# A change to a kernel

A Trainium2 kernel in raw Bass. Each change is traced through the code before it is run; then its result is given, and at the end why.

## The inputs

The reference program's inputs, by name, type and shape:

~~~text
x: float32 [4, 1024, 256]
ctx_1024: float32 [4, 77, 256]
mask_BxS2_bk0: bool [4, 77]
L0_attn_wq: float32 [1024, 256]
L0_attn_wk: float32 [1024, 256]
L0_attn_wv: float32 [1024, 256]
L0_attn_wo: float32 [256, 1024]
L0_xattn_Wq: float32 [256, 256]
L0_xattn_bq: float32 [256]
L0_xattn_Wkv: float32 [256, 512]
L0_xattn_bkv: float32 [512]
L0_xattn_Wo: float32 [256, 256]
L0_xattn_bo: float32 [256]
L0_ffn_w_red: float32 [256, 16]
L0_ffn_wg: float32 [8, 16]
L0_ffn_W1: float32 [8, 256, 512]
L0_ffn_b1: float32 [8, 512]
L0_ffn_W2: float32 [8, 512, 256]
L0_ffn_b2: float32 [8, 256]
L1_attn_W_qkv: float32 [256, 192]
L1_attn_b_qkv: float32 [192]
L1_attn_W_out: float32 [64, 256]
L1_attn_b_out: float32 [256]
L1_xattn_in_proj_weight: float32 [256, 768]
L1_xattn_in_proj_bias: float32 [768]
L1_xattn_out_proj_weight: float32 [256, 256]
L1_xattn_out_proj_bias: float32 [256]
L1_ffn_w_r: float32 [256, 1]
L1_ffn_b_r: float32 [1]
L1_ffn_W1: float32 [256, 1024]
L1_ffn_b1: float32 [1024]
L1_ffn_W2: float32 [1024, 256]
L1_ffn_b2: float32 [256]
~~~

## The kernel

This version passes the check below. Parts that the changes do not touch are left out, as marked.

~~~python
from contextlib import ExitStack
import concourse.bass as bass
from concourse import mybir
F32 = mybir.dt.float32
F32R = mybir.dt.float32r
ALU = mybir.AluOpType
ACT = mybir.ActivationFunctionType
AX = mybir.AxisListType
P = 128
D = 256
EPS = 1e-5
class Tally:
    def __init__(self, sems):
        self.sems = sems
        self.count = {}
# ... lines 16 to 18 left out
    def inc(self, name, n=1):
        self.count[name] = self.count.get(name, 0) + n
    def at(self, name, back=0):
        value = self.count.get(name, 0) - back
        if self.reg is not None and self.per.get(name, 0):
            assert value > 0 or self.mute, name
            return self.reg * self.per[name] + value
        return value
# ... lines 27 to 32 left out
        self.count = dict(start)
# ... lines 34 to 37 left out
        self.count = {k: start.get(k, 0) + trips * n for k, n in per.items()}
class Writer(Tally):
    def __init__(self, nc, eng, role, sems, weights=0):
        super().__init__(sems)
        self.nc, self.eng, self.role = nc, eng, role
        self.weights = weights
    def on(self, role):
        return self.role == role and not self.mute
    def wait(self, name, value):
        if isinstance(value, int) and value <= 0:
            return
        self.eng.wait_ge(self.sems[name], value)
    def waits(self, *pairs):
        pairs = [(name, value if isinstance(value, int) else self.eng.to_reg(value)) for name, value in pairs]
        if not all(isinstance(value, int) for _, value in pairs):
            self.eng.wait_ge(self.sems["w"], self.weights)
        for name, value in pairs:
            self.wait(name, value)
    def fixed(self, value):
        return value if isinstance(value, int) else self.eng.snap(value)
    def link(self, ins, name):
        if ins is not None:
            ins.then_inc(self.sems[name], 1)
        self.inc(name)
        if ins is not None:
            self.wait(name, self.at(name))
class Room:
    def __init__(self, nc, ctx, tag):
        self.nc, self.ctx, self.tag = nc, ctx, tag
        self.sems = []
# ... lines 68 to 71 left out
    def sb(self, name, shape, dt=F32):
        return self.ctx.enter_context(self.nc.sbuf_tensor(f"{self.tag}_{name}", shape, dt))
    def ps(self, name, shape, dt=F32):
        return self.ctx.enter_context(self.nc.psum_tensor(f"{self.tag}_{name}", shape, dt))
    def sem(self, name):
        self.sems.append(self.nc.alloc_semaphore(name=f"{self.tag}_{name}"))
        return self.sems[-1]
def make_identity(pool, tile, sem):
    pool.memset(tile[:, :], 0.0).then_inc(sem, 1)
    pool.wait_ge(sem, 1)
    pool.affine_select(out=tile[:, :], in_=tile[:, :], compare_op=ALU.not_equal, fill=1.0, base=0,
                       pattern=[[-1, P]], channel_multiplier=1).then_inc(sem, 1)
def layer0_self_attention(nc, x, wqT, wkT, wvT, woT, y):
    TOK = x.shape[0]
    HD = 64
    SEG = wqT.shape[1] // HD
    ROWS = SEG * HD
    GH = 4
    GT = GH * HD
    NG = TOK // GT
    KC = ROWS // P
    SCALE = HD ** -0.5
    RING = 4
    XB = 3
    with ExitStack() as ctx:
        m = Room(nc, ctx, "a")
        wq = m.sb("wq", [P, 2, SEG * HD])
        wk = m.sb("wk", [P, 2, SEG * HD])
# ... lines 100 to 126 stand in the diff
        mv = m.sb("mv", [P, 2, 2])
        rstd = m.sb("rstd", [P, 2, 2])
# ... lines 129 to 140 stand in the diff
            todo = [("T",)] + [("Q", c) for c in range(KC)] + [("K", c) for c in range(KC)] + \
                   [("V", tt, c2) for tt in range(2) for c2 in range(2)]
# ... lines 143 to 158 stand in the diff
                w.waits(("var", w.at("var")), ("mi", w.at("mi")))
                w.eng.dma_start(xg[:, bass.ds(slot, 1), :, :],
                                x[bass.ds(row, GT), :].rearrange("(t p) c -> p t c", p=P)).then_inc(sems["x"], 16)
# ... lines 162 to 168 stand in the diff
                if kind == "T":
                    w.wait("x", w.at("x"))
                    for cc in range(2):
                        for tt in range(2):
                            last = w.eng.transpose(psM[:, (2 * cc + tt) * P:(2 * cc + tt + 1) * P],
                                                   xs[:, tt, cc * P:(cc + 1) * P], ident[:, :])
                elif kind in "QK":
                    wt = wq if kind == "Q" else wk
                    c = what[1]
                    for cc in range(2):
                        last = w.eng.matmul(psM[:, 0:GT], wt[:, cc, c * P:(c + 1) * P], xT[:, cc, :],
                                            start=cc == 0, stop=cc == 1)
                elif kind == "V":
                    _, tt, c2 = what
# ... lines 183 to 191 stand in the diff
                        last = w.eng.matmul(psM[:, 0:D], oT[:, buf, c, :], wo[:, c, :], start=c == 0, stop=c == KC - 1)
                last.then_inc(sems["mi"], 1)
            w.inc("mi")
            if kind == "T":
                if w.on("scalar"):
                    w.wait("mi", w.at("mi"))
                    w.eng.activation(xT[:, :, :].rearrange("p a b -> p (a b)"), psM[:, :], ACT.Copy).then_inc(sems["md"], 1)
            elif kind in "QK":
                hi, lo = (qhi, qlo) if kind == "Q" else (khi, klo)
                c = what[1]
                src = psM[:, 0:GT].rearrange("p (h t) -> p h t", t=HD)
                def dst(t):
                    v = t[:, bass.ds(buf, 1), :, c * HD:(c + 1) * HD]
# ... lines 205 to 240 stand in the diff
                    w.wait("yo", w.at("yo"))
                    xr = xg[:, bass.ds(G % XB, 1), buf, :].rearrange("p a c -> p (a c)")
                    w.eng.tensor_tensor(res[:, buf, :], psM[:, 0:D], xr, ALU.add).then_inc(sems["md"], 1)
                    w.wait("md", w.at("md", -1))
                if w.on("vector"):
                    w.link(w.eng.bn_stats(bst[:, buf, :], res[:, buf, :]), "dv")
                    w.eng.memset(idle[:, :], 0.0)
                    w.eng.bn_aggr(mv[:, buf, :], bst[:, buf, :]).then_inc(sems["var"], 1)
# ... lines 249 to 262 stand in the diff
                w.eng.tensor_scalar(res[:, buf, :], res[:, buf, :], mv[:, buf, 0:1], rstd[:, buf, 1:2],
                                    ALU.subtract, ALU.mult).then_inc(sems["y"], 1)
            w.inc("y")
            if w.on("sync"):
                row = w.fixed(G * GT + buf * P)
                w.waits(("y", w.at("y")))
                w.eng.dma_start(y[bass.ds(row, P), :], res[:, buf, :]).then_inc(sems["yo"], 16)
            w.inc("yo", 16)
        def build(w, gbuf, j, b):
# ... lines 272 to 430 stand in the diff
                        load_x(w, G + 2)
        def walk(w):
            load_x(w, 0)
            misc(w, ("T",), 0, 0)
            load_x(w, 1)
            for kind in "QK":
                for c in range(KC):
                    misc(w, (kind, c), 0, 0)
            build(w, 0, 0, 0)
            build(w, 0, 1, 1)
            for tt in range(2):
# ... lines 442 to 457 stand in the diff
        def _(eng):
            for t, src in ((wq, wqT), (wk, wkT), (wv, wvT)):
                eng.dma_start(t[:, :, :], src.rearrange("(a p) o -> p a o", p=P)).then_inc(sems["w"], 16)
            eng.dma_start(wo[:, :, :], woT.rearrange("(c p) e -> p c e", p=P)).then_inc(sems["w"], 16)
            w = walk(Writer(nc, eng, "sync", sems, weights=64))
            w.wait("yo", w.at("yo"))
# ... lines 464 to 496 stand in the diff
    with ExitStack() as ctx:
        m = Room(nc, ctx, tag)
        came = m.sem("came")
        block = ctx.enter_context(nc.Block())
        @block.sync
        def _(eng):
            src = y.rearrange("(t p) c -> p t c", p=P)
            n = X.shape[1] // 4
            for i in range(4):
                eng.dma_start(X[:, i * n:(i + 1) * n, :], src[:, i * n:(i + 1) * n, :]).then_inc(came, 16)
            eng.wait_ge(came, 64)
def cross_attention(nc, tag, X, kv, w_q, b_q, w_k, b_k, w_v, b_v, w_o, b_o, mask):
    B, TK, _ = kv.shape
    NT = X.shape[1]
    TB = NT // B
    H, HD = 16, 16
    KP = 80
    NCH = H * KP // P
    HALF = H // 2
    SCALE = HD ** -0.5
    FAR = -1e30
    NW = 16 * (9 if mask is not None else 8)
    with ExitStack() as ctx:
        m = Room(nc, ctx, tag)
# ... lines 521 to 523 left out
        bv = m.sb("bv", [P, D])
        bo = m.sb("bo", [P, D])
        ident = m.sb("ident", [P, P])
# ... lines 527 to 530 left out
        kt = m.sb("kt", [P, 2, KP])
# ... lines 532 to 541 left out
        E = m.sb("E", [P, 2, H, KP])
        mx = m.sb("mx", [P, H])
        sm = m.sb("sm", [P, H])
        inv = m.sb("inv", [P, 2, H])
        pT = m.sb("pT", [P, NCH, P])
        oT = m.sb("oT", [P, 2, P])
        res = m.sb("res", [P, 2, D])
        bst = m.sb("bst", [P, 2, 6])
        mv = m.sb("mv", [P, 2, 2])
        rstd = m.sb("rstd", [P, 2, 2])
        mhalf = m.sb("mhalf", [P, 1])
        eps = m.sb("eps", [P, 1])
        idle = m.sb("idle", [1, 1])
        psQ = m.ps("psQ", [P, 2, 2, P])
        psS = m.ps("psS", [P, 4, 512])
        psP = m.ps("psP", [P, 2, 4, P])
        psO = m.ps("psO", [P, 2, D])
        names = ("cst", "cstv", "w", "cx", "ct", "cte", "kv", "kve", "vd", "dv", "xs", "tr", "xt", "q", "qe", "s",
                 "sa", "sb", "ex", "sm", "pn", "pt", "pe", "pv", "pve", "xb", "o", "var", "pl", "rstd", "y", "ph")
        sems = {n: m.sem(n) for n in names}
        block = ctx.enter_context(nc.Block())
        def prepare(w, b):
            if w.on("gpsimd"):
                w.waits(("ct", w.at("ct")))
                w.eng.dma_start(cx[0:TK, :], kv[bass.ds(b, 1), :, :].rearrange("b k c -> (b k) c")).then_inc(sems["cx"], 16)
# ... lines 567 to 574 left out
            if w.on("scalar"):
                w.wait("ct", w.at("ct"))
                w.wait("kv", w.at("kv"))
                w.eng.activation(cxT[:, :, :, :], psQ[:, 0, :, 0:KP].unsqueeze(2).to_broadcast([P, 2, HALF, KP]), ACT.Copy).then_inc(sems["cte"], 1)
            w.inc("cte")
            if w.on("tensor"):
# ... lines 581 to 585 left out
                for i in range(NCH // 2):
                    for cc in range(2):
                        rows = cxT[:, cc, :, :].rearrange("p h k -> p (h k)")[:, i * P:(i + 1) * P]
# ... lines 589 to 592 left out
            if w.on("vector"):
                w.wait("kv", w.at("kv"))
                w.wait("dv", w.at("dv"))
                w.wait("vd", w.at("vd"))
# ... lines 597 to 600 left out
                w.eng.tensor_tensor(vt[:, 4, :], psS[:, 2, 0:D], bv[:, :], ALU.add).then_inc(sems["kve"], 1)
                w.wait("kve", w.at("kve", -1))
                for hh in range(2):
# ... lines 604 to 606 left out
                    for i in range(NCH // 2):
                        w.eng.tensor_tensor(vall[:, bass.ds(b, 1), hh * 5 + i, :].rearrange("p b (h d) -> p (b h) d", d=HD),
                                            vt[:, i, hh * P:(hh + 1) * P].rearrange("p (h d) -> p h d", d=HD),
                                            vmask[:, i, :].unsqueeze(2).to_broadcast([P, HALF, HD]), ALU.mult)\
                            .then_inc(sems["vd"], 1)
# ... lines 612 to 651 left out
        def scores(w, t):
            b = t // TB
            if w.on("tensor"):
                w.wait("qe", w.at("qe"))
                w.wait("sa", w.at("sa"))
                for hh in range(2):
                    for g in range(2):
                        last = w.eng.matmul(psS[:, 2 * hh + g, 0:4 * KP], qT[:, hh, :],
                                            kblk[:, bass.ds(b, 1), hh, 4 * g:4 * g + 4, :].rearrange("p b h k -> p (b h k)"),
                                            start=True, stop=True)
                last.then_inc(sems["s"], 1)
            w.inc("s")
# ... lines 664 to 675 left out
                w.link(w.eng.tensor_reduce(mx[:, :], E[:, par, :, :], AX.X, ALU.max), "dv")
                w.eng.tensor_tensor(E[:, par, :, :], E[:, par, :, :], mx[:, :].unsqueeze(2).to_broadcast([P, H, KP]),
                                    ALU.subtract).then_inc(sems["sb"], 1)
# ... lines 679 to 690 left out
                w.link(w.eng.tensor_reduce(sm[:, :], E[:, par, :, :], AX.X, ALU.add), "dv")
# ... lines 692 to 707 left out
        def turn_p(w, i, par, later=1):
# ... lines 709 to 719 left out
                    last.then_inc(sems["ph"], 1)
# ... lines 721 to 736 left out
                last.then_inc(sems["pv"], 1)
# ... lines 738 to 758 left out
                w.link(w.eng.tensor_tensor(res[:, par, :], psO[:, 1, :], xb[:, :], ALU.add), "dv")
                w.link(w.eng.bn_stats(bst[:, par, :], res[:, par, :]), "dv")
                w.eng.memset(idle[:, :], 0.0)
                w.eng.bn_aggr(mv[:, par, :], bst[:, par, :]).then_inc(sems["var"], 1)
# ... lines 763 to 767 left out
                w.link(w.eng.tensor_tensor(rstd[:, par, 0:1], mv[:, par, 1:2], eps[:, :], ALU.add), "pl")
                w.eng.tensor_tensor(rstd[:, par, 1:2], rstd[:, par, 0:1], mhalf[:, :], ALU.pow).then_inc(sems["rstd"], 1)
# ... lines 770 to 778 left out
        def tile(w, t, par, left=3, first=False):
# ... lines 780 to 838 left out
        def _(eng):
            make_identity(eng, ident, sems["cst"])
            eng.memset(hmask[:, :], 1.0).then_inc(sems["cst"], 1)
            eng.memset(mhalf[:, :], -0.5).then_inc(sems["cst"], 1)
            eng.memset(eps[:, :], EPS).then_inc(sems["cst"], 1)
            eng.wait_ge(sems["cst"], 5)
            eng.affine_select(out=hmask[:, :], in_=hmask[:, :], compare_op=ALU.is_ge, fill=0.0, base=0,
                              pattern=[[-HD, HALF]], channel_multiplier=1).then_inc(sems["cst"], 1)
            eng.wait_ge(sems["cst"], 6)
            eng.affine_select(out=hmask[:, :], in_=hmask[:, :], compare_op=ALU.is_ge, fill=0.0, base=HD - 1,
                              pattern=[[HD, HALF]], channel_multiplier=-1).then_inc(sems["cst"], 1)
            eng.memset(vmask[:, :, :], 1.0).then_inc(sems["cst"], 1)
            eng.wait_ge(sems["cst"], 8)
            eng.affine_select(out=vmask[:, :, :], in_=vmask[:, :, :], compare_op=ALU.is_ge, fill=0.0, base=0,
                              pattern=[[P, NCH // 2], [-KP, HALF]], channel_multiplier=1).then_inc(sems["cst"], 1)
            eng.wait_ge(sems["cst"], 9)
            eng.affine_select(out=vmask[:, :, :], in_=vmask[:, :, :], compare_op=ALU.is_ge, fill=0.0, base=KP - 1,
                              pattern=[[-P, NCH // 2], [KP, HALF]], channel_multiplier=-1).then_inc(sems["cst"], 1)
            eng.wait_ge(sems["w"], NW)
            eng.wait_ge(sems["cstv"], 2)
# ... lines 859 to 861 left out
            eng.memset(cx[:, :], 0.0).then_inc(sems["cstv"], 1)
            eng.memset(mbias[:, :, :], FAR).then_inc(sems["cstv"], 1)
            eng.wait_ge(sems["cstv"], 2)
            eng.wait_ge(sems["w"], NW)
            if mask is not None:
                eng.tensor_scalar(mbias[:, :, 0:TK], mraw[:, :].bitcast(mybir.dt.uint8).rearrange("p (b k) -> p b k", k=TK), FAR, None, ALU.mult).then_inc(sems["cstv"], 1)
            else:
                eng.memset(mbias[:, :, 0:TK], 0.0).then_inc(sems["cstv"], 1)
            eng.tensor_scalar(bqs[:, :], bq[:, :], SCALE, None, ALU.mult).then_inc(sems["cstv"], 1)
            eng.wait_ge(sems["cstv"], 4)
            eng.wait_ge(sems["cst"], 10)
# ... lines 873 to 876 left out
            eng.wait_ge(sems["cstv"], 4)
# ... lines 878 to 881 left out
            eng.wait_ge(sems["cst"], 7)
            walk(Writer(nc, eng, "tensor", sems))
GELU = ACT.Gelu
def turn_tokens(nc, tag, X, xT):
    NT = X.shape[1]
    with ExitStack() as ctx:
        m = Room(nc, ctx, tag)
        ident = m.sb("ident", [P, P])
        xs = m.sb("xs", [P, 2, D])
        psT = m.ps("psT", [P, 2, 2, 256])
        sems = {n: m.sem(n) for n in ("cst", "xs", "tr", "xt")}
# ... lines 893 to 916 left out
            make_identity(eng, ident, sems["cst"])
# ... lines 918 to 925 left out
            eng.wait_ge(sems["cst"], 2)
            walk(Writer(nc, eng, "tensor", sems))
def expert_gates(nc, xT, w_red, wg, gates):
    NT = gates.shape[1]
    E, G = wg.shape
    TILES = 4
    with ExitStack() as ctx:
        m = Room(nc, ctx, "g")
        ident = m.sb("ident", [P, P])
# ... lines 935 to 938 left out
        half = m.sb("half", [E, 1])
# ... lines 940 to 943 left out
        mx = m.sb("mx", [P, NT])
# ... lines 945 to 947 left out
        first = m.sb("first", [P, E])
# ... lines 949 to 952 left out
        sems = {n: m.sem(n) for n in ("cst", "w", "nv", "np", "nt", "nte", "r", "re", "l", "le", "dv", "ex")}
# ... lines 954 to 991 left out
            make_identity(eng, ident, sems["cst"])
            eng.memset(half[:, :], 0.5).then_inc(sems["cst"], 1)
            for e in range(E):
                eng.memset(first[:, e:e + 1], float(E - e)).then_inc(sems["cst"], 1)
            eng.wait_ge(sems["cst"], 3 + E)
# ... lines 997 to 1004 left out
            eng.wait_ge(sems["dv"], 2)
# ... lines 1006 to 1008 left out
            eng.wait_ge(sems["cst"], 2)
# ... lines 1010 to 1025 left out
            w.link(eng.tensor_reduce(mx[:, :], lg[:, :, :], AX.X, ALU.max), "dv")
            eng.wait_ge(sems["cst"], 3 + E)
            w.link(eng.tensor_tensor(lg[:, :, :], lg[:, :, :], spread(mx), ALU.subtract), "dv")
            eng.wait_ge(sems["ex"], 1)
            w.link(eng.tensor_reduce(sm[:, :], ex[:, :, :], AX.X, ALU.add), "dv")
            w.link(eng.reciprocal(sc[:, :], sm[:, :]), "dv")
            w.link(eng.tensor_scalar(hit[:, :, :], lg[:, :, :], 0.0, None, ALU.is_equal), "dv")
            w.link(eng.tensor_tensor(hit[:, :, :], hit[:, :, :], first[:, :].unsqueeze(1).to_broadcast([P, NT, E]), ALU.mult), "dv")
            w.link(eng.tensor_reduce(hm[:, :], hit[:, :, :], AX.X, ALU.max), "dv")
            w.link(eng.tensor_tensor(hit[:, :, :], hit[:, :, :], spread(hm), ALU.is_equal), "dv")
            w.link(eng.tensor_tensor(gates[:, :, :], hit[:, :, :], spread(sc), ALU.mult), "dv")
def choose_tokens(nc, xT, w_r, b_r, scratch, keep, gates):
    NT = gates.shape[1]
    B = scratch.shape[0]
    S = scratch.shape[1]
    TB = NT // B
# ... lines 1042 to 1047 left out
        rows = m.sb("rows", [P, B, S])
# ... lines 1049 to 1051 left out
        sems = {n: m.sem(n) for n in ("w", "r", "re", "out", "back", "cnt")}
# ... lines 1053 to 1089 left out
def chosen_mlp(nc, X, xT, chosen, W1, b1, W2, b2, out):
    _, H = W1.shape
    NT = X.shape[1]
    HC = H // P
    NG = NT // 4
# ... lines 1095 to 1106 left out
        mv = m.sb("mv", [P, 2, 2])
        rstd = m.sb("rstd", [P, 2, 2])
        mhalf = m.sb("mhalf", [P, 1])
        eps = m.sb("eps", [P, 1])
        idle = m.sb("idle", [1, 1])
        psH = m.ps("psH", [P, 4, 512])
        psO = m.ps("psO", [P, 4, 512])
        sems = {n: m.sem(n) for n in ("cst", "cstv", "w", "h", "he", "o", "oe", "dv", "var", "pl", "rstd", "y", "st")}
# ... lines 1115 to 1130 left out
        def normed(w, t, par, later=0):
# ... lines 1132 to 1143 left out
        def down(w, g, par, later, first=False):
# ... lines 1145 to 1166 left out
                    w.eng.bn_aggr(mv[:, b, :], bst[:, b, :]).then_inc(sems["var"], 1)
# ... lines 1168 to 1173 left out
                    w.link(w.eng.tensor_tensor(rstd[:, b, 0:1], mv[:, b, 1:2], eps[:, :], ALU.add), "pl")
                    w.eng.tensor_tensor(rstd[:, b, 1:2], rstd[:, b, 0:1], mhalf[:, :], ALU.pow).then_inc(sems["rstd"], 1)
# ... lines 1176 to 1203 left out
            eng.memset(mhalf[:, :], -0.5).then_inc(sems["cst"], 1)
            eng.memset(eps[:, :], EPS).then_inc(sems["cst"], 1)
            eng.wait_ge(sems["cst"], 2)
# ... lines 1207 to 1209 left out
            eng.tensor_scalar(f[:, :], chosen[:, :, 0], -1.0, 2.0, ALU.mult, ALU.add).then_inc(sems["cstv"], 1)
            eng.wait_ge(sems["cstv"], 1)
# ... lines 1212 to 1222 left out
def layer1_self_attention(nc, X, xT, w_qkv, b_qkv, w_out, b_out, B):
    NT = X.shape[1]
    TB = NT // B
    S = TB * P
    HD = w_out.shape[0]
    KC = S // P
# ... lines 1229 to 1321 left out
        def max_tile(w, u):
            k = bank(w)
            if w.on("tensor"):
                w.wait("pxr", w.at("pxr", 1 if u else 0))
                w.eng.matmul(psX[:, k, :], qA[:, (u // 2) * P:(u // 2 + 1) * P], kA[:, (u % 2) * 512:(u % 2 + 1) * 512],
                             start=True, stop=True).then_inc(sems["px"], 1)
            w.inc("px")
            if w.on("vector"):
                w.wait("px", w.at("px"))
                w.eng.tensor_reduce(mxs[:, u // 2, u % 2:u % 2 + 1], psX[:, k, :], AX.X, ALU.max).then_inc(sems["pxr"], 1)
            w.inc("pxr")
# ... lines 1333 to 1355 left out
        def scores(w, kc):
            n = w.count.get("e", 0) % RING
            if w.on("tensor"):
                if kc == 0:
                    w.wait("pxr", w.at("pxr"))
                w.wait("e", w.at("e", RING - 2))
                for a, q in ((0, 0), (0, 1), (1, 0), (1, 1)):
                    kt, qt = (kB, qB) if a else (kA, qA)
                    last = w.eng.matmul(psS[:, n + q, :], kt[:, kc * P:(kc + 1) * P], qt[:, q * 512:(q + 1) * 512],
                                        start=a == 0, stop=a == 1)
                    if a:
                        last.then_inc(sems["s"], 1)
            for q in range(2):
                w.inc("s")
                if w.on("scalar"):
                    w.wait("s", w.at("s"))
                    w.wait("pv", w.at("e", RING - 1))
                    w.eng.activation(pr[:, n + q, :], psS[:, n + q, :], ACT.Exp, scale=SCALE).then_inc(sems["e"], 1)
                w.inc("e")
        def values(w, kc):
            for q in range(2):
                n = w.count.get("pv", 0) % RING
                if w.on("tensor"):
                    w.wait("nm", w.at("nm"))
                    w.wait("e", w.at("pv", -1))
                    w.eng.matmul(psO[:, q, :], vd[:, kc, :], pr[:, n, :],
                                 start=kc == 0, stop=kc == KC - 1).then_inc(sems["pv"], 1)
                w.inc("pv")
        def divide(w):
            if w.on("scalar"):
                w.wait("pv", w.at("pv"))
                w.wait("ot", w.at("ot"))
                w.eng.activation(oU[:, :, :], psO[:, :, :], ACT.Copy).then_inc(sems["nm"], 1)
            w.inc("nm")
            if w.on("vector"):
                w.wait("nm", w.at("nm"))
                w.link(w.eng.transpose(turned[:, :], oU[HD:P, :, :].rearrange("p a b -> p (a b)")), "dv")
                w.link(w.eng.reciprocal(inv[:, :], turned[:, 0:S:32]), "dv")
                w.link(w.eng.transpose(rec[:, :], inv[:, :].unsqueeze(2).to_broadcast([HD, 32, 32])), "dv")
                w.wait("px", w.at("px"))
                w.eng.tensor_tensor(oT[:, :], oU[0:HD, :, :].rearrange("p a b -> p (a b)"), rec[:, :], ALU.mult)\
                    .then_inc(sems["ot"], 1)
            else:
                w.inc("dv", 3)
            w.inc("ot")
# ... lines 1401 to 1522 left out
def route_tokens(nc, gates, score, pos, rows):
    NT, E = gates.shape[1], gates.shape[2]
    NJ = rows.shape[1]
# ... lines 1526 to 1598 left out
def sort_tokens(nc, X, pos, xs):
    NT = X.shape[1]
    NJ = xs.shape[0] // P
# ... lines 1602 to 1655 left out
def expert_mlps(nc, xs, rows, W1, b1, W2, b2, os):
    E, _, H = W1.shape
    NJ = rows.shape[1]
# ... lines 1659 to 1887 left out
def two_layers(nc, a, out):
    B, TK, _ = a["ctx"].shape
    TOK = a["x"].shape[0]
    NT = TOK // P
    E = a["L0_ffn_W1"].shape[0]
# ... lines 1893 to 1950 left out
~~~

## The check

Each version is built for the chip and then run in the instruction-level simulator with its race detector on. The run must end, and the outputs must be finite and agree with the reference within bounds. A version can fail by a data race, a semaphore race, a deadlock, NaN or inf, wrong values, a read of memory that it has not written, or a refusal by the build. The simulator fills memory that was never written with NaN and refuses most reads of bytes that still belong to an earlier tile. The race detector takes semaphore waits and drains, with what follows from them, as order. Queue order serves between TensorE's matmuls and transposes, except in the row-tile case below; on another engine it does not order a compute instruction's write after an earlier compute instruction's read, whatever the distance. It also counts as data races, when nothing orders them, two engines on one PSUM bank and 32-partition quadrant, reads included; two matmuls from different row tiles of one tiling mode into one bank and quadrant; and two Pool instructions in which different Q7 cores both read or both write the same 16 partitions, the cores being counted from each operand's start partition. A wait on an engine's compute instruction covers its earlier compute instructions. Most reads of SBUF or PSUM bytes last written under another tensor's name are refused, padding included.

## Change 1, to the kernel above

~~~diff
--- before.py
+++ after.py
@@ -100,27 +100,25 @@
         wv = m.sb("wv", [P, 2, SEG * HD])
         wo = m.sb("wo", [P, KC, D])
         ident = m.sb("ident", [P, P])
-        rowmask = m.sb("rowmask", [16, KC, P], mybir.dt.bfloat16)
+        ones = m.sb("ones", [P, HD])
         xs = m.sb("xs", [P, 2, D])
         xg = m.sb("xg", [P, XB, 2, D])
         xT = m.sb("xT", [P, 2, GT])
         qhi, qlo, khi, klo = (m.sb(n, [P, 2, GH, 512], F32R) for n in ("qhi", "qlo", "khi", "klo"))
-        vghi, vglo = (m.sb(n, [P, 2, 2 * 512], F32R) for n in ("vghi", "vglo"))
+        vg = m.sb("vg", [P, 2, 2 * 512])
         qA = m.sb("qA", [P, 2, ROWS], F32R)
         qB = m.sb("qB", [P, 2, ROWS], F32R)
         kA = m.sb("kA", [P, 2, ROWS], F32R)
         kB = m.sb("kB", [P, 2, ROWS], F32R)
-        vhi = m.sb("vhi", [P, 2, KC, 2 * HD], F32R)
-        vlo = m.sb("vlo", [P, 2, KC, HD], F32R)
-        pr = m.sb("pr", [P, 2, 512])
-        plo = m.sb("plo", [P, RING, 512], F32R)
-        phi = m.sb("phi", [P, RING, 512], F32R)
-        mxs = m.sb("mxs", [P, KC, 2])
-        mall = m.sb("mall", [P, KC])
-        m16 = m.sb("m16", [P, 2 * KC], F32R)
-        oU = m.sb("oU", [P, 2, 512])
-        rec = m.sb("rec", [HD, 2, 512])
-        inv = m.sb("inv", [HD, ROWS // 32])
+        vd = m.sb("vd", [P, 2, KC, HD])
+        pr = m.sb("pr", [P, RING, ROWS])
+        total = m.sb("total", [P, 2, ROWS])
+        nmax = m.sb("nmax", [P, KC])
+        m16 = m.sb("m16", [P, KC, 2], F32R)
+        oU = m.sb("oU", [P, 512])
+        turned = m.sb("turned", [P, 512])
+        rec = m.sb("rec", [P, 512])
+        inv = m.sb("inv", [P, 512 // 32])
         oT = m.sb("oT", [P, 2, KC, P])
         res = m.sb("res", [P, 2, D])
         bst = m.sb("bst", [P, 2, 6])
@@ -129,12 +127,12 @@
         mhalf = m.sb("mhalf", [P, 1])
         eps = m.sb("eps", [P, 1])
         idle = m.sb("idle", [1, 1])
-        psS = m.ps("psS", [P, 2, 512])
-        psO = m.ps("psO", [P, 2, 512])
+        psS = m.ps("psS", [P, 2, 2, 512])
         psX = m.ps("psX", [P, 2, 512])
+        psO = m.ps("psO", [P, 512])
         psM = m.ps("psM", [P, 512])
-        names = ("cst", "cstv", "w", "x", "mi", "md", "ch", "ba0", "ba1", "bb0", "bb1", "bv", "mx", "mxr", "m16", "s", "e", "ph", "lo",
-                 "pv", "nm", "ot", "var", "pl", "rstd", "y", "yo", "dv")
+        names = ("cst", "cstv", "w", "x", "mi", "md", "ch", "b0", "b1", "bv", "mx", "mxr", "m16", "mt", "mb", "s", "e",
+                 "ad", "pv", "nm", "ot", "var", "pl", "rstd", "y", "yo", "dv")
         sems = {n: m.sem(n) for n in names}
         block = ctx.enter_context(nc.Block())
         def task_list():
@@ -143,16 +141,16 @@
             slots = {}
             for j in range(GH):
                 for kc in range(KC):
-                    if kc == 6:
-                        slots[j, kc] = ("M",)
-                    elif kc == 3 and j % 2 == 0:
+                    if kc == 2:
+                        slots[j, kc] = ("S",)
+                    elif kc == 5 and j % 2 == 0:
                         slots[j, kc] = ("O",)
-                    elif (j, kc) >= (0, 1) and todo:
+                    elif todo:
                         slots[j, kc] = todo.pop(0)
             assert not todo
             return slots
         SLOTS = task_list()
-        XPLAN = {1: 3, 2: 3, 3: 3, 4: 3, 5: 4}
+        XPLAN = {1: 1, 2: 1, 3: 1, 4: 2, 5: 2, 6: 1}
         def load_x(w, g):
             if w.on("sync"):
                 row, slot = w.fixed(g % NG * GT), w.fixed(g % XB)
@@ -162,7 +160,7 @@
                 w.eng.dma_start(xs[:, :, :], x[bass.ds(row, GT), :].rearrange("(t p) c -> p t c", p=P))\
                     .then_inc(sems["x"], 16)
             w.inc("x", 32)
-        def misc(w, what, G, buf):
+        def misc(w, what, G, buf, more=True):
             kind = what[0]
             if w.on("tensor"):
                 w.wait("md", w.at("md"))
@@ -183,9 +181,11 @@
                     for cc in range(2):
                         last = w.eng.matmul(psM[:, :], xT[:, cc, tt * P:(tt + 1) * P],
                                             wv[:, cc, c2 * 512:(c2 + 1) * 512], start=cc == 0, stop=cc == 1)
-                elif kind == "M":
-                    w.wait("m16", w.at("m16"))
-                    last = w.eng.transpose(psM[0:16, 0:P], m16[:, :].bitcast(F32), ident[:, :])
+                elif kind == "S":
+                    w.wait("ad", w.at("ad", 1 if more else 0))
+                    for q in range(2):
+                        last = w.eng.matmul(psM[q * HD:(q + 1) * HD, :], ones[:, :], total[:, buf, q * 512:(q + 1) * 512],
+                                            start=True, stop=True)
                 elif kind == "O":
                     w.wait("ot", w.at("ot"))
                     for c in range(KC):
@@ -205,36 +205,27 @@
                     return v.rearrange("p b h t -> p (b h) t")
                 if w.on("scalar"):
                     if what == ("Q", 0):
-                        for n in ("ba0", "ba1", "bb0", "bb1"):
+                        for n in ("b0", "b1"):
                             w.wait(n, w.at(n))
                     w.wait("mi", w.at("mi"))
                     w.eng.activation(dst(hi), src, ACT.Copy).then_inc(sems["ch"], 1)
                 w.inc("ch")
                 if w.on("vector"):
                     if what == ("Q", 0):
-                        for n in ("ba0", "ba1", "bb0", "bb1"):
+                        for n in ("b0", "b1"):
                             w.wait(n, w.at(n))
                     w.wait("ch", w.at("ch"))
                     w.eng.tensor_tensor(dst(lo), src, dst(hi).bitcast(F32), ALU.subtract).then_inc(sems["md"], 1)
             elif kind == "V":
                 _, tt, c2 = what
-                part = slice(c2 * 512, (c2 + 1) * 512)
                 if w.on("scalar"):
                     w.wait("bv", w.at("bv"))
                     w.wait("mi", w.at("mi"))
-                    w.eng.activation(vghi[:, tt, part], psM[:, :], ACT.Copy).then_inc(sems["ch"], 1)
-                w.inc("ch")
-                if w.on("vector"):
-                    w.wait("bv", w.at("bv"))
-                    w.wait("ch", w.at("ch"))
-                    w.eng.tensor_tensor(vglo[:, tt, part], psM[:, :], vghi[:, tt, part].bitcast(F32), ALU.subtract)\
-                        .then_inc(sems["md"], 1)
-            elif kind == "M":
+                    w.eng.activation(vg[:, tt, c2 * 512:(c2 + 1) * 512], psM[:, :], ACT.Copy).then_inc(sems["md"], 1)
+            elif kind == "S":
                 if w.on("vector"):
                     w.wait("mi", w.at("mi"))
-                    w.eng.tensor_tensor(qB[HD:HD + 16, buf, :].rearrange("p (b t) -> p b t", t=P),
-                                        psM[0:16, 0:P].unsqueeze(1).to_broadcast([16, KC, P]),
-                                        rowmask[:, :, :], ALU.mult).then_inc(sems["md"], 1)
+                    w.eng.transpose(turned[:, :], psM[:, :]).then_inc(sems["md"], 1)
             elif kind == "O":
                 if w.on("vector"):
                     w.wait("mi", w.at("mi"))
@@ -249,14 +240,15 @@
                 else:
                     w.inc("dv")
                 w.inc("var")
-                if w.on("gpsimd"):
-                    w.wait("var", w.at("var"))
-                    w.link(w.eng.tensor_tensor(rstd[:, buf, 0:1], mv[:, buf, 1:2], eps[:, :], ALU.add), "pl")
-                    w.eng.tensor_tensor(rstd[:, buf, 1:2], rstd[:, buf, 0:1], mhalf[:, :], ALU.pow).then_inc(sems["rstd"], 1)
-                else:
-                    w.inc("pl")
-                w.inc("rstd")
             w.inc("md")
+        def root(w, buf):
+            if w.on("gpsimd"):
+                w.wait("var", w.at("var"))
+                w.link(w.eng.tensor_tensor(rstd[:, buf, 0:1], mv[:, buf, 1:2], eps[:, :], ALU.add), "pl")
+                w.eng.tensor_tensor(rstd[:, buf, 1:2], rstd[:, buf, 0:1], mhalf[:, :], ALU.pow).then_inc(sems["rstd"], 1)
+            else:
+                w.inc("pl")
+            w.inc("rstd")
         def norm_out(w, G, buf):
             if w.on("vector"):
                 w.wait("rstd", w.at("rstd"))
@@ -272,159 +264,166 @@
             if w.on("sync"):
                 gbuf = w.fixed(gbuf)
                 w.waits(("md", w.at("md")), ("s", w.at("s")))
-                for t, rows, src in ((qA, 0, qhi), (qA, HD, qhi), (kA, 0, khi), (kA, HD, klo)):
+                for t, rows, src in ((qA, 0, qhi), (kA, 0, khi), (qA, HD, qhi), (kB, HD, khi), (kA, HD, klo), (qB, HD, qlo)):
                     for par in range(2):
                         w.eng.dma_start(t[rows:rows + HD, b, par * 512:(par + 1) * 512].bitcast(F32),
-                                        src[par * HD:(par + 1) * HD, bass.ds(gbuf, 1), j, :].bitcast(F32)).then_inc(sems[f"ba{b}"], 16)
-                for t, src in ((qB, qlo), (kB, khi)):
-                    for par in range(2):
-                        w.eng.dma_start(t[0:HD, b, par * 512:(par + 1) * 512].bitcast(F32),
-                                        src[par * HD:(par + 1) * HD, bass.ds(gbuf, 1), j, :].bitcast(F32)).then_inc(sems[f"bb{b}"], 16)
-            w.inc(f"ba{b}", 8 * 16)
-            w.inc(f"bb{b}", 4 * 16)
+                                        src[par * HD:(par + 1) * HD, bass.ds(gbuf, 1), j, :].bitcast(F32)).then_inc(sems[f"b{b}"], 16)
+            w.inc(f"b{b}", 12 * 16)
         def build_v(w, j, b):
             if w.on("sync"):
-                w.waits(("md", w.at("md")), ("pv", w.at("pv")))
+                w.waits(("md", w.at("md")), ("pv", w.at("pv", 2)))
                 tt, half = j // 2, j % 2
-                for to, src in ((vhi, vghi), (vlo, vglo)):
-                    for c2 in range(2):
-                        w.eng.dma_start(to[c2 * HD:(c2 + 1) * HD, b, :, 0:HD].bitcast(F32),
-                                        src[half * HD:(half + 1) * HD, tt, c2 * 512:(c2 + 1) * 512]
-                                        .rearrange("p (k d) -> p k d", d=HD).bitcast(F32)).then_inc(sems["bv"], 16)
-            w.inc("bv", 4 * 16)
-        def max_tile(w, u, b):
+                for c2 in range(2):
+                    w.eng.dma_start(vd[c2 * HD:(c2 + 1) * HD, b, :, :],
+                                    vg[half * HD:(half + 1) * HD, tt, c2 * 512:(c2 + 1) * 512]
+                                    .rearrange("p (k d) -> p k d", d=HD)).then_inc(sems["bv"], 16)
+            w.inc("bv", 2 * 16)
+        def max_pair(w, u, b):
             if w.on("tensor"):
                 if u == 0:
-                    w.wait(f"ba{b}", w.at(f"ba{b}"))
-                w.wait("mxr", w.at("mxr", 1))
-                w.eng.matmul(psX[:, u % 2, :], qA[:, b, (u // 2) * P:(u // 2 + 1) * P], kA[:, b, (u % 2) * 512:(u % 2 + 1) * 512],
-                             start=True, stop=True).then_inc(sems["mx"], 1)
+                    w.wait(f"b{b}", w.at(f"b{b}"))
+                    w.wait("mb", w.at("mb"))
+                w.wait("mxr", w.at("mxr"))
+                cols = slice(u * P, (u + 1) * P)
+                w.eng.matmul(psX[:, 0, :], qA[0:HD, b, cols], kA[0:HD, b, 0:512], start=True, stop=True)
+                w.eng.matmul(psX[:, 1, :], qA[HD:P, b, cols], kB[HD:P, b, 512:1024], start=True, stop=True)\
+                    .then_inc(sems["mx"], 1)
             w.inc("mx")
             if w.on("vector"):
                 w.wait("mx", w.at("mx"))
-                w.eng.tensor_reduce(mxs[:, u // 2, u % 2:u % 2 + 1], psX[:, u % 2, :], AX.X, ALU.max).then_inc(sems["mxr"], 1)
+                w.eng.tensor_reduce(nmax[:, u:u + 1], psX[:, :, :].rearrange("p a b -> p (a b)"), AX.X, ALU.max, negate=True)\
+                    .then_inc(sems["mxr"], 1)
             w.inc("mxr")
         def max_rows(w):
             if w.on("vector"):
                 w.wait("mxr", w.at("mxr"))
-                w.link(w.eng.tensor_reduce(mall[:, :], mxs[:, :, :], AX.X, ALU.max), "dv")
-                w.link(w.eng.tensor_scalar(m16[:, 0:KC], mall[:, :], -1.0, None, ALU.mult), "dv")
-                w.eng.scalar_tensor_tensor(out=m16[:, KC:2 * KC], in0=mall[:, :], scalar=-1.0,
-                                           in1=m16[:, 0:KC].bitcast(F32), op0=ALU.mult, op1=ALU.subtract)\
-                    .then_inc(sems["m16"], 1)
+                w.link(w.eng.tensor_copy(m16[:, :, 0], nmax[:, :]), "dv")
+                w.eng.tensor_tensor(m16[:, :, 1], nmax[:, :], m16[:, :, 0].bitcast(F32), ALU.subtract).then_inc(sems["m16"], 1)
             else:
-                w.inc("dv", 2)
+                w.inc("dv")
             w.inc("m16")
+        def max_turned(w, b):
+            if w.on("tensor"):
+                w.wait("m16", w.at("m16"))
+                for u in range(KC):
+                    last = w.eng.transpose(psX[0:2, u // 4, (u % 4) * P:(u % 4 + 1) * P], m16[:, u, :].bitcast(F32), ident[:, :])
+                last.then_inc(sems["mt"], 1)
+            w.inc("mt")
+            if w.on("scalar"):
+                w.wait("mt", w.at("mt"))
+                w.eng.activation(qB[0:2, b, :], psX[0:2, :, :].rearrange("p a b -> p (a b)"), ACT.Copy).then_inc(sems["mb"], 1)
+            w.inc("mb")
         def scores(w, kc, b):
+            half = kc % 2
             if w.on("tensor"):
                 if kc == 0:
-                    w.wait(f"bb{b}", w.at(f"bb{b}"))
-                    w.wait("md", w.at("md"))
-                w.wait("e", w.at("e"))
+                    w.wait(f"b{b}", w.at(f"b{b}"))
+                    w.wait("mb", w.at("mb"))
+                w.wait("e", w.at("e", 1))
                 for a, q in ((0, 0), (0, 1), (1, 0), (1, 1)):
                     kt, qt = (kB, qB) if a else (kA, qA)
-                    last = w.eng.matmul(psS[:, q, :], kt[:, b, kc * P:(kc + 1) * P], qt[:, b, q * 512:(q + 1) * 512],
+                    last = w.eng.matmul(psS[:, half, q, :], kt[:, b, kc * P:(kc + 1) * P], qt[:, b, q * 512:(q + 1) * 512],
                                         start=a == 0, stop=a == 1)
-                    if a:
-                        last.then_inc(sems["s"], 1)
-            n = self_ring(w)
-            for q in range(2):
-                w.inc("s")
-                if w.on("scalar"):
-                    w.wait("s", w.at("s"))
-                    w.wait("lo", w.at("e", 1))
-                    w.eng.activation(pr[:, q, :], psS[:, q, :], ACT.Exp, scale=SCALE).then_inc(sems["e"], 1)
-                    w.wait("e", w.at("e", -1))
-                    w.wait("pv", w.at("e", RING - 1))
-                    w.eng.activation(phi[:, n + q, :], pr[:, q, :], ACT.Copy).then_inc(sems["ph"], 1)
-                w.inc("e")
-                w.inc("ph")
-        def low_parts(w):
-            for q in range(2):
-                n = (w.count["ph"] - 2 + q) % RING
-                if w.on("gpsimd"):
-                    w.wait("ph", w.at("ph", 1 - q))
-                    w.eng.tensor_tensor(plo[:, n, :], pr[:, q, :], phi[:, n, :].bitcast(F32),
-                                        ALU.subtract).then_inc(sems["lo"], 1)
-                w.inc("lo")
-        def self_ring(w):
-            return w.count.get("e", 0) % RING
-        def values_high(w, kc, b):
+                last.then_inc(sems["s"], 1)
+            w.inc("s")
+            n = w.count.get("e", 0) % RING
+            if w.on("scalar"):
+                w.wait("s", w.at("s"))
+                w.wait("pv", w.at("e", RING - 1))
+                w.wait("ad", w.at("ad", 1 if kc in (2, 3, 4) else 2))
+                w.eng.activation(pr[:, n, :], psS[:, half, :, :].rearrange("p a b -> p (a b)"), ACT.Exp, scale=SCALE)\
+                    .then_inc(sems["e"], 1)
+            w.inc("e")
+        def add_up(w, kc, buf):
+            if kc == 0:
+                return
+            n = (w.count["pv"] - 1) % RING
+            if w.on("gpsimd"):
+                w.wait("e", w.at("pv"))
+                if kc == 1:
+                    w.wait("ot", w.at("ot"))
+                else:
+                    w.wait("ad", w.at("ad"))
+                first = pr[:, (n - 1) % RING, :] if kc == 1 else total[:, buf, :]
+                w.eng.tensor_tensor(total[:, buf, :], first, pr[:, n, :], ALU.add).then_inc(sems["ad"], 1)
+            w.inc("ad")
+        def values(w, kc, b):
+            n = w.count.get("pv", 0) % RING
             if w.on("tensor"):
                 if kc == 0:
                     w.wait("bv", w.at("bv"))
                     w.wait("nm", w.at("nm"))
+                w.wait("e", w.at("pv", -1))
                 for q in range(2):
-                    n = (w.count.get("pv", 0) + q) % RING
-                    w.wait("ph", w.at("pv", -1 - q))
-                    w.eng.matmul(psO[:, q, :], vhi[:, b, kc, :], phi[:, n, :], start=kc == 0, stop=False)
-                    w.eng.matmul(psO[0:HD, q, :], vlo[:, b, kc, :], phi[:, n, :], start=False, stop=False)
-        def values_low(w, kc, b):
-            for q in range(2):
-                n = w.count.get("pv", 0) % RING
-                if w.on("tensor"):
-                    w.wait("lo", w.at("pv", -1))
-                    w.eng.matmul(psO[:, q, :], vhi[:, b, kc, :], plo[:, n, :],
-                                 start=False, stop=kc == KC - 1).then_inc(sems["pv"], 1)
-                w.inc("pv")
-        def divide(w, j):
+                    last = w.eng.matmul(psO[q * HD:(q + 1) * HD, :], vd[:, b, kc, :], pr[:, n, q * 512:(q + 1) * 512],
+                                        start=kc == 0, stop=kc == KC - 1)
+                last.then_inc(sems["pv"], 1)
+            w.inc("pv")
+        def take_out(w):
             if w.on("scalar"):
                 w.wait("pv", w.at("pv"))
                 w.wait("ot", w.at("ot"))
-                w.eng.activation(oU[:, :, :], psO[:, :, :], ACT.Copy).then_inc(sems["nm"], 1)
+                w.eng.activation(oU[:, :], psO[:, :], ACT.Copy).then_inc(sems["nm"], 1)
             w.inc("nm")
-            if w.on("vector"):
+        def divide(w, j):
+            if w.on("vector"):
+                w.wait("md", w.at("md"))
+                w.link(w.eng.reciprocal(inv[:, :], turned[:, 0:512:32]), "dv")
+                w.link(w.eng.transpose(rec[:, :], inv[:, :].unsqueeze(2).to_broadcast([P, 16, 32])), "dv")
                 w.wait("nm", w.at("nm"))
-                w.link(w.eng.transpose(rec[:, :, :].rearrange("p a b -> p (a b)"), oU[HD:P, :, :].rearrange("p a b -> p (a b)")), "dv")
-                w.link(w.eng.reciprocal(inv[:, :], rec[:, :, :].rearrange("p a b -> p (a b)")[:, 0:ROWS:32]), "dv")
-                w.link(w.eng.transpose(rec[:, :, :].rearrange("p a b -> p (a b)"),
-                                       inv[:, :].unsqueeze(2).to_broadcast([HD, 32, 32]).rearrange("p a b -> p a b")), "dv")
-                for q in range(2):
-                    w.eng.tensor_tensor(oT[q * HD:(q + 1) * HD, j // 2, :, (j % 2) * HD:(j % 2 + 1) * HD],
-                                        oU[0:HD, q, :].rearrange("p (c t) -> p c t", t=HD),
-                                        rec[:, q, :].rearrange("p (c t) -> p c t", t=HD), ALU.mult)\
-                        .then_inc(sems["ot"], 1)
+                w.eng.tensor_tensor(oT[:, j // 2, :, (j % 2) * HD:(j % 2 + 1) * HD],
+                                    oU[:, :].rearrange("p (c t) -> p c t", t=HD),
+                                    rec[:, :].rearrange("p (c t) -> p c t", t=HD), ALU.mult).then_inc(sems["ot"], 1)
             else:
-                w.inc("dv", 3)
-            w.inc("ot", 2)
+                w.inc("dv", 2)
+            w.inc("ot")
         def group(w, G, first=False, last=False):
             for j in range(GH):
                 more = not (last and j == GH - 1)
                 b, nb = j % 2, (j + 1) % 2
+                old = not (first and j == 0)
                 for kc in range(KC):
+                    u = sum(XPLAN.get(i, 0) for i in range(kc))
                     n = XPLAN.get(kc, 0) if more else 0
-                    u = sum(XPLAN.get(i, 0) for i in range(kc))
-                    def max_tiles(first, last):
-                        for i in range(first, min(last, n)):
-                            max_tile(w, u + i, nb)
-                    if kc < KC - 1:
-                        scores(w, kc + 1, b)
-                    elif more:
-                        scores(w, 0, nb)
-                    if kc == KC - 2 and not (last and j >= 2):
-                        build(w, (G + (j + 2) // GH) % 2, (j + 2) % GH, b)
-                    max_tiles(0, 1)
                     task = SLOTS.get((j, kc))
-                    if task == ("M",) and more:
-                        misc(w, task, G, nb)
-                    values_high(w, kc, b)
-                    max_tiles(1, 2)
-                    if task and task[0] != "M":
-                        if task[0] == "O":
-                            if not (first and j == 0):
+                    def do_task():
+                        if task is None:
+                            return
+                        if task[0] == "S":
+                            if old:
+                                misc(w, task, G, (j + 1) % 2)
+                                divide(w, (j - 1) % GH)
+                        elif task[0] == "O":
+                            if old:
                                 misc(w, task, G - (j == 0), 1 if j == 0 else 0)
                         elif not last:
                             misc(w, task, G + 1, (G + 1) % 2)
-                    max_tiles(2, n)
-                    values_low(w, kc, b)
-                    if more or kc < KC - 1:
-                        low_parts(w)
-                    if more and kc == 5:
+                    if kc < KC - 1:
+                        scores(w, kc + 1, b)
+                    if kc == KC - 2 and not (last and j >= 2):
+                        build(w, (G + (j + 2) // GH) % 2, (j + 2) % GH, b)
+                    if n:
+                        max_pair(w, u, nb)
+                    if kc == 0:
+                        do_task()
+                    values(w, kc, b)
+                    if n > 1:
+                        max_pair(w, u + 1, nb)
+                    if kc == 6 and more:
                         max_rows(w)
                     if kc == KC - 1:
-                        divide(w, j)
-                    if kc == 4 and j % 2 == 0 and not (first and j == 0):
-                        norm_out(w, G - (j == 0), 1 if j == 0 else 0)
+                        take_out(w)
+                        if more:
+                            max_turned(w, nb)
+                    if kc:
+                        do_task()
+                    if kc == KC - 1 and more:
+                        scores(w, 0, nb)
+                    add_up(w, kc, j % 2)
+                    if kc == 7 and j % 2 == 0 and old:
+                        root(w, 1 if j == 0 else 0)
+                    if kc == 1 and j % 2 == 1 and not (first and j == 1):
+                        norm_out(w, G - (j == 1), 1 if j == 1 else 0)
                     if kc == 1 and more:
                         build_v(w, (j + 1) % GH, nb)
                     if kc == 7 and j == 1 and not last:
@@ -442,16 +441,18 @@
                 for c2 in range(2):
                     misc(w, ("V", tt, c2), 0, 0)
             build_v(w, 0, 0)
-            for u in range(2 * KC):
-                max_tile(w, u, 0)
+            for u in range(KC):
+                max_pair(w, u, 0)
             max_rows(w)
-            misc(w, ("M",), 0, 0)
+            max_turned(w, 0)
             scores(w, 0, 0)
-            low_parts(w)
             group(w, 0, first=True)
             w.loop(w.eng, NG - 2, lambda i: group(w, i + 1))
             group(w, NG - 1, last=True)
+            misc(w, ("S",), NG - 1, 1, more=False)
+            divide(w, GH - 1)
             misc(w, ("O",), NG - 1, 1)
+            root(w, 1)
             norm_out(w, NG - 1, 1)
             return w
         @block.sync
@@ -464,33 +465,27 @@
         @block.gpsimd
         def _(eng):
             make_identity(eng, ident, sems["cst"])
-            eng.memset(rowmask[:, :, :], 0.0).then_inc(sems["cst"], 1)
-            eng.wait_ge(sems["cst"], 3)
-            for off in (0, KC):
-                eng.affine_select(out=rowmask[:, :, :], in_=rowmask[:, :, :], compare_op=ALU.not_equal, fill=1.0,
-                                  base=-off, pattern=[[-1, KC], [0, P]], channel_multiplier=1).then_inc(sems["cst"], 1)
-                eng.wait_ge(sems["cst"], 4 if off == 0 else 5)
             eng.memset(mhalf[:, :], -0.5).then_inc(sems["cst"], 1)
             eng.memset(eps[:, :], EPS).then_inc(sems["cst"], 1)
-            eng.wait_ge(sems["cst"], 7)
+            eng.wait_ge(sems["cst"], 4)
             walk(Writer(nc, eng, "gpsimd", sems))
         @block.vector
         def _(eng):
-            eng.memset(vhi[:, :, :, HD:2 * HD].bitcast(F32), 1.0).then_inc(sems["cstv"], 1)
-            eng.memset(qB[HD:P, :, :].bitcast(F32), 0.0).then_inc(sems["cstv"], 1)
-            eng.memset(kB[HD:P, :, :].bitcast(F32), 0.0).then_inc(sems["cstv"], 1)
+            eng.memset(ones[:, :], 1.0).then_inc(sems["cstv"], 1)
+            eng.memset(qB[0:HD, :, :].bitcast(F32), 0.0).then_inc(sems["cstv"], 1)
+            eng.memset(kB[0:HD, :, :].bitcast(F32), 0.0).then_inc(sems["cstv"], 1)
             eng.wait_ge(sems["cstv"], 3)
-            eng.memset(kB[HD:HD + 16, :, :].bitcast(F32), 1.0).then_inc(sems["cstv"], 1)
-            eng.wait_ge(sems["cst"], 6)
+            eng.memset(kB[0:2, :, :].bitcast(F32), 1.0).then_inc(sems["cstv"], 1)
             walk(Writer(nc, eng, "vector", sems))
         @block.scalar
         def _(eng):
             eng.preload_act_table(ACT.Exp)
+            eng.wait_ge(sems["cstv"], 4)
             walk(Writer(nc, eng, "scalar", sems))
         @block.tensor
         def _(eng):
             eng.wait_ge(sems["w"], 64)
-            eng.wait_ge(sems["cst"], 6)
+            eng.wait_ge(sems["cst"], 2)
             eng.wait_ge(sems["cstv"], 4)
             walk(Writer(nc, eng, "tensor", sems))
 def load_tokens(nc, y, X, tag):
~~~

### Trace

1. Diff inventory.
 - Tensors: `rowmask`, `vghi/vglo`, `vhi/vlo`, `plo`, `phi`, `mxs`, `mall` go; `ones`, `vg`, `vd`, `total`, `nmax`, `turned` come; `pr` becomes a ring of 4 × ROWS.
 - PSUM: `psS` [P,2,2,512], `psX` 2 banks, `psO` one, `psM` one.
 - Semaphores: `b0/b1`, `mt`, `mb`, `ad` are new.
 - Task slots: S at kc 2, O at kc 5 (even j); `XPLAN` is redone.
 - `misc`: kind S sums `total`; V is one ScalarE copy; `root` is split out.
 - `build` changes to 12 DMAs; `build_v` waits `pv` with back 2.
 - `max_pair`, `max_turned`, `add_up`, `take_out`, `divide`, `group`, the tail of `walk` and the constants are rewritten.

2. Space. PSUM is 4+2+1+1 = 8 banks, which fits. In SBUF the removed tensors outweigh the new ones (two 8 KiB V buffers become one, while `pr` plus `total` is 24 KiB against 20 KiB). No growth.

3. Constants. VectorE reaches `cstv` 4 after `kB[0:2]`, and ScalarE and TensorE wait 4. Pool makes 2 identity increments plus 2 = 4. `ones` and the zero rows of `qB`/`kB` are written before use. The DMAs touch only partitions 64 and up of `qB`/`kB`. The score is khi·qhi + klo·qhi + khi·qlo + maxima, so the algebra holds.

4. Does `max_pair` clash? Its row tiles 0-63 and 64-127 write `psX` banks 0 and 1 separately. The next pair waits all of `mxr`, and u=0 also waits `mb`. The transposes wait `m16`, which follows `mxr`. `nmax` is rewritten only after mb→mt→m16. Closed.

5. `psS`: `half = kc % 2`, and `w.wait("e", w.at("e", 1))` with E exps counted requires index E-2 done, the same half. Closed.

6. Is a `pr` slot freed by Pool before exp rewrites it? There are seven adds per head, and base is `ad` at the head's start. Index kc reuses the slot of chunk kc-4.
 - kc=1: count base, needs the previous head's chunk 5 (base-2); back 2.
 - kc=2: count base, needs chunk 6 (base-1); back 1.
 - kc=3: count base+1, needs base; back 1.
 - kc=4: count base+2, chunk 0 is read by the first add (base+1); back 1.
 - kc=5: base+3, needs base+1; back 2. kc=7: base+5, needs base+3; back 2.
 - kc=0 is issued before add 7: base+6 needs base+4; back 2.
 All exact. TensorE's reads are covered by `pv` at E-3.

7. `total`: S in head j waits `ad` back 1, which drops only the kc=1 add of head j. Rewriting a buffer at kc=1 waits `ot`, which includes the divide whose S read that buffer. The final S uses back 0 and buffer 1. Closed.

8. `divide`: every row of a `psM` half holds the same sums, so block transpose, reciprocal and a second transpose give 1/total per column. Is `rec` rewritten while the previous multiply reads it? VectorE waits the `dv` of a later reciprocal, and a wait on an engine's compute instruction covers its earlier compute instructions. Closed.

9. Slots: free places are 6, 7, 6, 7. T and Q0-4 fall in j0; Q5-7 and K0-3 in j1; K4-7 and V(0,0), V(0,1) in j2; V(1,0), V(1,1) in j3 at kc 0 and 1. V writes `vg` after waiting `bv`, with `build_v` of head 3 issued at j2 kc1. Head 0 of the next group is built at j3 kc1 after V(1,1). `build` at j2 kc6 comes after K7. `root` at kc 7 of even j precedes `norm_out` at kc 1 of odd j. Closed.

10. `build_v` after its changed wait: `w.waits(("md", w.at("md")), ("pv", w.at("pv", 2)))`, called at kc 1 of head j. The `pv` count there is base+2, so the wait asks only for base: head j-1 finished. That protects the `vd[nb]` bytes. Does it also keep the new `bv` increments behind TensorE's wait for head j's `bv`? That wait is in `values` at kc 0 of head j, and pv = base does not reach it.

11. Does `md` supply the missing order? In a group that is not last, head j has a task at kc 1 (Q0, Q6, K5, V(1,1)), whose matmul is issued after `values(0)`, hence after the `bv` wait. Its `md` increment is in the count sync waits for. Ordered in the first group and in the loop.

12. The last group, j=0: `elif not last` skips T and Q0. The latest `md` at kc 1 is S of the previous group at j3 kc2. `pv` base is the end of previous head 3. Sync's waits between its two `build_v` calls (the `build` at j3 kc6, on `md` and `s`) concern PE work before `values(0)` of head 0. Nothing there shows that head 0's two V DMAs, issued at previous j3 kc1, have landed. Sync may therefore issue head 1's two DMAs, each with `.then_inc(sems["bv"], 16)`, before TensorE passes `bv` ≥ N for head 0. Per the Trainium skill's DMA page, two in-flight DMAs sharing one semaphore can fill each other's count, and DMAs on one queue do not complete in order. So different increments can meet this wait.

13. Other heads of the last group. j=1: `norm_out` precedes `build_v`; its `y` comes after VectorE's reduce of the kc-1 `max_pair`, which TensorE issued after `values(0)`, so sync is ordered. j=2: no task, no `norm_out`; the latest `md` is S at j1. Same gap again, between `bv` for heads 2 and 3.

14. Other shared counters. `b{b}`: a later build waits `s`, after TensorE's wait. `x`: waits `mi`. `yo`: the next `y` follows a `yo` wait. `md` from two engines is serialised by TensorE's `md` wait. Only `bv` is open.

15. Weighing: values, slots and buffers add up. The one gap is the relaxed `pv` wait in the last group, where the tasks that hid it are absent. It lies in the order itself, so a detector going by waits should meet it whatever the timing: the `bv` wait can be met by later increments. A semaphore race is the forecast, with vd's unordered read as its data side.

Verdict before the run: it fails with a semaphore race (chance of passing: 22 in 100).

### Result

The version failed with a semaphore race.

~~~text
SemaphoreRace: SP (I-442) increments semaphore 109:a_bv from 1952 to 1968 and is not ordered after PE (I-3878)'s wait for it >= 1952, which can be met by SP (I-393) (incremented it to 1936), SP (I-394) (incremented it to 1952) and also by SP (I-394) (incremented it to 1952) and this update: on hardware the wait may pass after either.
~~~

## Trying a fix

Steps 10 to 12 found this: SP I-442, head 1's first V DMA in the last group, can help meet PE I-3878's wait for `a_bv` >= 1952 (61 x 32). The repair can put it after that wait; `pv` back 1 asks for exactly `values(0)`, and covers head 2 too.

~~~diff
--- before.py
+++ after.py
@@ -272,5 +272,5 @@
         def build_v(w, j, b):
             if w.on("sync"):
-                w.waits(("md", w.at("md")), ("pv", w.at("pv", 2)))
+                w.waits(("md", w.at("md")), ("pv", w.at("pv", 1)))
                 tt, half = j // 2, j % 2
                 for c2 in range(2):
~~~

At kc 1 the wait now asks `pv` for base+1, counted by matmuls that TensorE issues after its `bv` wait, so every later V DMA is ordered behind it. The prologue value is -1 and is skipped; `values(0)` needs only V DMAs issued before, so no deadlock arises. No memory is added. The remaining risk is a second fault in the large rewrite, hidden so far, such as an unordered `ad` count or a value out of bounds. Chance of passing: 80 in 100.

The patched version passed the check.

The pass confirms that waiting for `values(0)` closes the race; the patched version was not run on a chip. The patch cures the fault and keeps the change apart from this line. It gives up only the V DMAs' freedom to be issued before `values(0)` ends, and the `pv` wait still does not ask for `values(1)`. The place "in the last group" rests on `NG`, and so on a `TOK` that is not printed. No other place needs mending.

## Why change 1 failed

An increment that a wait did not count is safe if it is ordered after the wait, or after the increments that were counted; here it was neither. The message names the increment and the wait that break this rule. Before the change `w.at("pv")` took in the `values_low` matmuls of chunks 0 and 1 of the current head, all issued after the `bv` wait in `values_high`. By the Trainium skill's DMA page a chip could read stale `vd`; not run there.

The trace in hindsight. Step 10 found the weak `pv` wait, and step 12 decided the case by showing that in the last group at j=0 the latest `md` is S of the previous head 3. Step 1 says that `build` changes to 12 DMAs, but it had 12 before (8 on `ba`, 4 on `bb`); what changed is which rows they fill, their order and the single semaphore per buffer. Recounting step 6 gives the same backs, and step 9 the same slots (6, 7, 6, 7). Step 13's second gap, between heads 2 and 3, is not in the message; the same `pv` change closes it in the patched version. That version's pass also bears out, for the simulator, what steps 4 and 6 to 8 conclude about `psX`, `pr`, `total` and `rec`.

To carry over. When a wait before a DMA is relaxed to protect only its buffer, check that the DMA's increment is still ordered after the consumer's wait on the shared completion semaphore, or after the increments which that wait counts, above all in the last group, where skipped tasks remove other waits.
